# Placing the large SBUF tensors at a fixed offset modulo 512 bytes, with reordered allocations, trimmed small tensors and one added set of waits

A Trainium2 kernel in raw Bass, reviewed for correctness before it was run.

## The reference

~~~python
import numpy as np
import jax
import jax.numpy as jnp
def _softmax(x, axis=-1):
    return jax.nn.softmax(x, axis=axis)
def _gelu(x):
    return jax.nn.gelu(x, approximate=True)
def _silu(x):
    return jax.nn.silu(x)
def _sigmoid(x):
    return jax.nn.sigmoid(x)
def _layernorm(x, axis=-1, eps=1e-05):
    m = jnp.mean(x, axis=axis, keepdims=True)
    v = jnp.var(x, axis=axis, keepdims=True)
    return (x - m) / jnp.sqrt(v + eps)
def _scatter_add(tgt, idx, src, axis=0):
    return tgt.at[idx].add(src)
def _segment_sum(src, seg, n):
    return jax.ops.segment_sum(src, seg, n)
kernel_name = 'mk_decoder_postln_d1_seqx_r4_6032bb'
def setup_inputs(seed: int=0):
    np.random.seed(seed)
    _w = jnp.asarray
    def _rec_inputs():
        import jax
        import jax.numpy as jnp
        _rk = jax.random.key(seed)
        x = -0.000125 + 0.9999 * jax.random.normal(jax.random.fold_in(_rk, 1), (4, 512, 512), jnp.float32)
        _lenS = 512 - jax.random.randint(jax.random.fold_in(_rk, 7), (4,), 0, max(1, 512 // 4) + 1, jnp.int32)
        _lenS2 = 512 - jax.random.randint(jax.random.fold_in(_rk, 8), (4,), 0, max(1, 512 // 4) + 1, jnp.int32)
        itok_BxS_13_99985 = jax.random.randint(jax.random.fold_in(_rk, 11), (4, 512), 13, 99986, jnp.int32)
        _ctx_2048P = jax.random.normal(jax.random.fold_in(_rk, 12), (4, 16, 512), jnp.float32)
        _ctx_2048c = jax.random.dirichlet(jax.random.fold_in(_rk, 512), 0.3 * jnp.ones((16,), jnp.float32), (4, 512))
        _ctx_2048t = jnp.einsum('bsk,bkd->bsd', _ctx_2048c, _ctx_2048P)
        _ctx_2048t = _ctx_2048t * jax.lax.rsqrt(jnp.mean(jnp.square(_ctx_2048t)) + 1e-12) * 0.953939
        ctx_2048 = 6.82029e-06 + 0.0200006 * (_ctx_2048t + 0.3 * jax.random.normal(jax.random.fold_in(_rk, 612), (4, 512, 512), jnp.float32))
        return (x, itok_BxS_13_99985, ctx_2048)
    x, itok_BxS_13_99985, ctx_2048 = _rec_inputs()
    def _L0_attn_setup():
        import jax, jax.numpy as jnp
        import numpy as np
        HEADS = 16
        key = jax.random.key(seed)
        ks = jax.random.split(key, 5)
        B, T, D = (2, 512, 512)
        s = 0.02
        return {'x': jax.random.normal(ks[0], (B, T, D), dtype=jnp.float32), 'Wq': jax.random.normal(ks[1], (D, D), dtype=jnp.float32) * s, 'Wk': jax.random.normal(ks[2], (D, D), dtype=jnp.float32) * s, 'Wv': jax.random.normal(ks[3], (D, D), dtype=jnp.float32) * s, 'Wo': jax.random.normal(ks[4], (D, D), dtype=jnp.float32) * s}
    _L0_attn_all = _L0_attn_setup()
    _L0_attn_in = {k: v for k, v in _L0_attn_all.items() if k in ('Wq', 'Wk', 'Wv', 'Wo')}
    del _L0_attn_all
    def _L0_xattn_setup():
        import jax, jax.numpy as jnp
        import numpy as np
        B, S, D = (4, 1024, 512)
        E = 4
        F = 2048 // E
        VOCAB = 25000
        key = jax.random.key(seed)
        k1, k2, k3, k4, k5 = jax.random.split(key, 5)
        hidden_states = jax.random.normal(k1, (B, S, D), dtype=jnp.float32)
        token_ids = jax.random.randint(k2, (B, S), 0, VOCAB, dtype=jnp.int64)
        Wg = jax.random.normal(k3, (E, F, D), dtype=jnp.float32) * 0.02
        Wu = jax.random.normal(k4, (E, F, D), dtype=jnp.float32) * 0.02
        Wd = jax.random.normal(k5, (E, D, F), dtype=jnp.float32) * 0.02
        return {'hidden_states': hidden_states, 'token_ids': token_ids, 'Wg': Wg, 'Wu': Wu, 'Wd': Wd}
    _L0_xattn_all = _L0_xattn_setup()
    _L0_xattn_in = {k: v for k, v in _L0_xattn_all.items() if k in ()}
    del _L0_xattn_all
    def _L0_ffn_setup():
        import jax, jax.numpy as jnp
        import numpy as np
        def _sparsify_2to4(h):
            B, S, I = h.shape
            g = h.reshape(B, S, I // 4, 4)
            a = jnp.abs(g)
            _, idx = jax.lax.top_k(a, 2)
            pos = jnp.arange(4)
            mask = (pos == idx[..., 0:1]) | (pos == idx[..., 1:2])
            return (g * mask.astype(g.dtype)).reshape(B, S, I)
        key = jax.random.key(seed)
        k1, k2, k3, k4 = jax.random.split(key, 4)
        B, S, H, I = (4, 512, 512, 2048)
        x = jax.random.normal(k1, (B, S, H), dtype=jnp.float32)
        w_gate = jax.random.normal(k2, (H, I), dtype=jnp.float32) / np.sqrt(H)
        w_up = jax.random.normal(k3, (H, I), dtype=jnp.float32) / np.sqrt(H)
        w_down = jax.random.normal(k4, (I, H), dtype=jnp.float32) / np.sqrt(I)
        return {'x': x, 'w_gate': w_gate, 'w_up': w_up, 'w_down': w_down}
    _L0_ffn_all = _L0_ffn_setup()
    _L0_ffn_in = {k: v for k, v in _L0_ffn_all.items() if k in ('w_gate', 'w_up', 'w_down')}
    del _L0_ffn_all
    return {'x': x, 'itok_BxS_13_99985': itok_BxS_13_99985, 'ctx_2048': ctx_2048, 'L0_attn_Wq': _L0_attn_in['Wq'], 'L0_attn_Wk': _L0_attn_in['Wk'], 'L0_attn_Wv': _L0_attn_in['Wv'], 'L0_attn_Wo': _L0_attn_in['Wo'], 'L0_ffn_w_gate': _L0_ffn_in['w_gate'], 'L0_ffn_w_up': _L0_ffn_in['w_up'], 'L0_ffn_w_down': _L0_ffn_in['w_down']}
def reference(x, itok_BxS_13_99985, ctx_2048, L0_attn_Wq, L0_attn_Wk, L0_attn_Wv, L0_attn_Wo, L0_ffn_w_gate, L0_ffn_w_up, L0_ffn_w_down):
    import jax
    import jax.numpy as jnp
    def _L0_attn_ref(x, Wq, Wk, Wv, Wo):
        import jax, jax.numpy as jnp
        import numpy as np
        HEADS = 16
        B, T, _ = x.shape
        H = HEADS
        Dh = Wq.shape[1] // H
        q = (x @ Wq).reshape(B, T, H, Dh)
        k = (x @ Wk).reshape(B, T, H, Dh)
        v = (x @ Wv).reshape(B, T, H, Dh)
        scores = jnp.einsum('bthd,bshd->bhts', q, k)
        mask = jnp.tril(jnp.ones((T, T), dtype=scores.dtype))
        scores = scores * mask
        attn = jax.nn.softmax(scores / T ** 0.5, axis=-1)
        out = jnp.einsum('bhts,bshd->bthd', attn, v).reshape(B, T, H * Dh)
        return out @ Wo
    def _L0_xattn_ref(hidden_states, token_ids, Wg, Wu, Wd):
        import jax, jax.numpy as jnp
        import numpy as np
        B, S, D = (4, 1024, 512)
        E = 4
        F = 2048 // E
        VOCAB = 25000
        tokens_per_expert = VOCAB // E
        tid = jnp.clip(token_ids, 0, VOCAB - 1)
        expert_ids = jnp.minimum(tid // tokens_per_expert, E - 1)
        out = jnp.zeros_like(hidden_states)
        for e in range(E):
            g = jax.nn.silu(jnp.einsum('bsd,fd->bsf', hidden_states, Wg[e]))
            u = jnp.einsum('bsd,fd->bsf', hidden_states, Wu[e])
            y = jnp.einsum('bsf,df->bsd', g * u, Wd[e])
            out = jnp.where((expert_ids == e)[..., None], y, out)
        return out
    def _L0_ffn_ref(x, w_gate, w_up, w_down):
        import jax, jax.numpy as jnp
        import numpy as np
        def _sparsify_2to4(h):
            B, S, I = h.shape
            g = h.reshape(B, S, I // 4, 4)
            a = jnp.abs(g)
            _, idx = jax.lax.top_k(a, 2)
            pos = jnp.arange(4)
            mask = (pos == idx[..., 0:1]) | (pos == idx[..., 1:2])
            return (g * mask.astype(g.dtype)).reshape(B, S, I)
        h = jax.nn.silu(jnp.einsum('bsh,hi->bsi', x, w_gate)) * jnp.einsum('bsh,hi->bsi', x, w_up)
        h_sparse = _sparsify_2to4(h)
        return jnp.einsum('bsi,ih->bsh', h_sparse, w_down)
    x = _layernorm(x + _L0_attn_ref(x, L0_attn_Wq, L0_attn_Wk, L0_attn_Wv, L0_attn_Wo), axis=-1)
    x = _layernorm(x + _L0_xattn_ref(x, itok_BxS_13_99985, ctx_2048, ctx_2048, ctx_2048), axis=-1)
    x = _layernorm(x + _L0_ffn_ref(x, L0_ffn_w_gate, L0_ffn_w_up, L0_ffn_w_down), axis=-1)
    return x
_drawn_inputs = setup_inputs
def setup_inputs(seed=0):
    import zlib
    import numpy as np
    out = dict(_drawn_inputs(seed))
    spreads = {}
    factors = {'L0_attn_Wq': 8.0, 'L0_attn_Wk': 8.0, 'L0_attn_Wv': 3.335, 'L0_attn_Wo': 3.335}
    for name, (base, spread) in spreads.items():
        noise = np.random.default_rng([zlib.crc32(name.encode()), seed]).standard_normal(out[name].shape)
        drawn = base * np.exp(spread * noise) if base else spread * noise
        out[name] = jnp.asarray(drawn.astype(out[name].dtype))
    for name, factor in factors.items():
        out[name] = (out[name] * factor).astype(out[name].dtype)
    return out
~~~

## The kernel before

This version passed the check below.

Parts that the change does not touch are left out, as marked.

~~~python
from contextlib import ExitStack
import concourse.bass as bass
from concourse import mybir
F32 = mybir.dt.float32
F32R = mybir.dt.float32r
BF16 = mybir.dt.bfloat16
F16 = mybir.dt.float16
I32 = mybir.dt.int32
ALU = mybir.AluOpType
ACT = mybir.ActivationFunctionType
AX = mybir.AxisListType
P = 128
HEADS = 16
EPS = 1e-5
NEG = -3.0e38
def wait_apart(eng, passed, waits):
    for sem, value in waits:
        eng.wait_ge(sem, value)
    eng.sem_inc(passed, 1)
def matmul3(pe, out, a, b, steps, first=0, last=None):
    chain = [(k, i, j) for k in range(steps) for i, j in ((0, 0), (0, 1), (1, 0))]
    last = len(chain) if last is None else last
    for n in range(first, last):
        k, i, j = chain[n]
        ins = pe.matmul(out, a(k, i), b(k, j), start=(n == 0), stop=(n == len(chain) - 1))
    return ins
def attention(nc, w_dram, w_split, stacks, ident, idx_all, x_t, x_raw, s_xraw, x_rows,
              sorted_rows, s_sc, route, context, scratch, B, T, D):
    KT = D // P
    NB = T // P
    HD = D // HEADS
    SLOTS = P // HD
    HPT = P // HD
    NM = D // P
    UPH = NB - 1
    UPM = HPT * UPH
    UPB = NM * UPM
    AHEAD_S, AHEAD_MAX, AHEAD_HI, AHEAD_LO, AHEAD_V = 3, 2, -1, -1, -2
    RP = 4
    scale = 1.0 / float(T) ** 0.5
    wh, wl = w_split
    with ExitStack() as ctx:
        def sb(name, shape, dt):
            return ctx.enter_context(nc.sbuf_tensor(name, shape, dt))
        def sem(name):
            return ctx.enter_context(nc.semaphore(name))
        x_turned = x_raw[:, :].rearrange("p (k t) -> p k t", k=KT)
        x_res = x_raw[:, :].rearrange("p (r d) -> p r d", r=NB)
        x_hl = [sb("x_hi", [P, KT, T], F32R), sb("x_lo", [P, KT, T], F32R)]
        qk_hl = [[sb(f"{n}_{h}", [P, T], F32R) for h in ("hi", "lo")] for n in "qk"]
        stack_all = stacks[:, 0:4 * HPT * T].rearrange("p (s i h t) -> p s i h t", s=2, i=2, h=HPT)
        stack = [[stack_all[:, side, i] for i in range(2)] for side in range(2)]
        V0, V1, V2, ONE, VW = HD, 2 * HD, 0, 3 * HD, 3 * HD + 2
        v3 = sb("v3", [P, NB, HEADS, VW], BF16)
        v_rest = [sb(f"v_rest{i}", [P, D], F32) for i in range(2)]
        v_tail = sb("v_tail", [P, NB - 1, D], F32)
        probs = [sb(f"probs{i}", [P, T], F32) for i in range(RP)]
        pt_hi = [sb(f"pt_hi{i}", [P, T], F16) for i in range(RP)]
        pt_lo = [sb(f"pt_lo{i}", [P, T], F16) for i in range(RP)]
        o_raw = sb("o_raw", [P, NB, HEADS, HD], F32)
        o_part = [sb(f"o_part{i}", [P, NB, VW], F32) for i in range(2)]
        o_tmp = [sb(f"o_tmp{i}", [P, NB - 1, HPT, HD], F32) for i in range(2)]
        ot_hl = [[sb(f"ot_{h}{i}", [P, KT, P], F32R) for i in range(2)] for h in ("hi", "lo")]
        mask = sb("mask", [P, T], F32)
        minus_one = sb("minus_one", [P, 1], F32)
        eps = sb("ln1_eps", [P, 1], F32)
        ones_bf = sb("ones_bf", [P, P], BF16)
        smax = sb("smax", [P, NB, HEADS], F32)
        nmax = sb("nmax", [P, NB, HEADS], F32)
        rsum = sb("rsum", [P, NB, HEADS], F32)
        c_up = sb("c_up", [P, NB, HEADS], F32)
        n_up = sb("n_up", [P, NB, HEADS], F32)
        den = sb("den", [P, NB, HEADS], F32)
        den2 = sb("den2", [P, NB, HEADS], F32)
        rinv = sb("rinv", [P, NB, HEADS], F32)
        z = [sb(f"z{i}", [P, D], F32) for i in range(NB)]
        s_pad = sem("s_pad")
        def quarters(t):
            return t.rearrange("p (k n) -> p k n", k=KT)
        head, rest = slice(0, P), slice(P, D)
        v_raw = [probs[k][:, :] for k in range(KT)]
        wo_raw = [z[k][:, :] for k in range(KT)]
        qk_raw = [quarters(z[0][:, :]), quarters(z[1][:, :]),
                  quarters(o_raw[:, 0:NB - 1, :, :].rearrange("p r h d -> p (r h d)")),
                  quarters(v_tail[:, :, :].rearrange("p r d -> p (r d)"))]
        s_x0 = [sem(f"s_x0{k}") for k in range(KT)]
# ... lines 87 to 94 left out
        issued = sb("issued", [P, 1], F32)
        ln = LayerNorm(nc, ctx, "ln1", D)
        bank = [ctx.enter_context(nc.psum_tensor(f"bank{i}", [P, 512], F32)) for i in range(8)]
        S, TP, OB, PJ = bank[0:3], bank[3:5], bank[5:7], bank[7]
        VB, OT, WB = bank[0:4], bank[5:7], (bank[4], bank[7])
        SF = [(bank[3], bank[5], bank[6])] + [(bank[3],) * 3] * (B - 1)
        SR, TR, OR = len(S), len(TP), len(OB)
# ... lines 102 to 154 left out
        G_AHEAD = 4
# ... lines 156 to 158 left out
        LAST_ROW_AT = 2
        SPLIT_FROM, SPLIT_TO = 21, 30
        LAST = B - 1
        LB = (PJ, S[0], S[1], S[2])
        turn_at = {25: 0, 33: 1, 46: 2}
        MOST, ALL = 3 * (KT - 1), 3 * KT
# ... lines 165 to 171 left out
        ALONE = HEADS - 1
        def sum_parts(eng, side, b, c):
            part = [o_part[c % 2][:, :, i:i + HD] for i in (V0, V1, V2)]
            n = 3 * (b if side else b * ALONE + c)
            eng.wait_ge(s_oe, b * HEADS + c + 1)
            eng.tensor_tensor(part[1], part[1], part[2], ALU.add).then_inc(s_os[side], 1)
            eng.tensor_copy(rsum[:, :, c:c + 1], o_part[c % 2][:, :, ONE:ONE + 1]).then_inc(s_os[side], 1)
            eng.wait_ge(s_os[side], PRIMED + n + 1)
            eng.tensor_tensor(o_raw[:, :, c, :], part[0], part[1], ALU.add).then_inc(s_os[side], 1)
        def norm_heads(eng, side, b, m):
            per_batch = (NM - 1, 1)[side]
# ... lines 183 to 211 left out
        PRIMED = 1
# ... lines 213 to 217 left out
        NCONST = 6 + NB
        @block.gpsimd
        def _(pool):
# ... lines 221 to 224 left out
            def v_last(b, j):
                pool.wait_ge(s_v1, b * NB + j + 1)
                pool.tensor_tensor(v3[:, j, :, V2:V2 + HD], v_rest[j % 2][:, :].rearrange("p (h d) -> p h d", d=HD),
                                   v3[:, j, :, V1:V1 + HD], ALU.subtract).then_inc(s_v2, 1)
            pool.sem_inc(s_os[0], PRIMED)
            pool.sem_inc(s_os[1], PRIMED)
# ... lines 231 to 295 left out
        def _(sp):
# ... lines 297 to 304 left out
            def stack_in(b, g):
# ... lines 306 to 309 left out
                for slot, half in enumerate(order):
                    sp.dma_start(stack[side][m % 2][slot * HD:(slot + 1) * HD, :, :].bitcast(F32),
                                 scratch[side][half].rearrange("(h r) t -> r h t", r=HD)).then_inc(s_st[side], 16)
            def stack_up(b, g):
                halves_out(b, g)
# ... lines 315 to 358 left out
        def _(pe):
# ... lines 360 to 394 left out
            def values(b, u):
                m, h, rows = units[u]
                c = m * HPT + h
                if u % UPH == 0 and c >= OR:
                    pe.wait_ge(s_oe, b * HEADS + c - OR + 1)
                pe.wait_ge(s_lo, b * UPB + u + 1)
                for r, place in places_of(rows)[0]:
# ... lines 402 to 407 left out
                ins.then_inc(s_pv, 1)
            def v_product(j, fresh=False, steps=range(KT)):
                for k0 in steps:
                    if fresh:
# ... lines 412 to 525 left out
        def _(act):
# ... lines 527 to 532 left out
            def exps(b, u):
# ... lines 534 to 536 left out
                if u >= RP:
                    act.wait_ge(s_T, b * UPB + u - RP + 1)
                for r, at in places_of(rows)[0]:
                    ins = act.activation(probs[u % RP][:, at:at + cols(r)], S[u % SR][:, at:at + cols(r)], ACT.Exp,
                                         bias=nmax[:, r, c:c + 1])
                ins.then_inc(s_e, 1)
            def hi(b, u):
                n = places_of(units[u][2])[1]
                act.wait_ge(s_T, b * UPB + u + 1)
                if u >= RP:
                    act.wait_ge(s_pv, b * UPB + u - RP + 1)
                act.activation(pt_hi[u % RP][:, 0:n], TP[u % TR][:, 0:n], ACT.Copy).then_inc(s_hi, 1)
            def x_split(b, k):
                if b == 0:
# ... lines 551 to 554 left out
            def v_split(b, blocks):
                for j in blocks:
                    act.wait_ge(s_vp, b * NB + j + 1)
                    act.activation(v3[:, j, :, V0:V0 + HD], VB[j][:, :].rearrange("p (h d) -> p h d", d=HD), ACT.Copy).then_inc(s_v0, 1)
                for j in blocks:
                    act.wait_ge(s_vr, b * NB + j + 1)
# ... lines 561 to 659 left out
        def _(dve):
# ... lines 661 to 676 left out
            def negated(b, u):
                m, h, rows = units[u]
                c = m * HPT + h
                rs = slice(rows[-1], rows[0] + 1, 2) if len(rows) > 1 else slice(rows[0], rows[0] + 1)
                dve.wait_ge(s_mx, (b * HEADS + c) * NB + rows_done[u % UPH])
                if u in x_lo_met and b < LAST:
                    for r in rows:
# ... lines 684 to 688 left out
                else:
                    dve.tensor_scalar(nmax[:, rs, c:c + 1], smax[:, rs, c:c + 1], -1.0, None,
                                      ALU.mult).then_inc(s_nm, 1)
            def lo(b, u):
                n = places_of(units[u][2])[1]
                dve.wait_ge(s_hi, b * UPB + u + 1)
# ... lines 695 to 736 left out
            def batch(b, more):
                places = (routing, route.places(dve))[b] if b < 2 else iter(())
                for u in range(0 if b > 0 else -AHEAD_MAX, UPB - AHEAD_LO):
# ... lines 740 to 744 left out
                    if u + AHEAD_LO >= 0:
                        lo(b, u + AHEAD_LO)
                    if fresh:
                        negated(b, u + AHEAD_MAX)
# ... lines 749 to 759 left out
                if not more:
# ... lines 761 to 763 left out
                    for r in range(NB):
                        add_x(b, r)
                        if r > 0:
                            ln.turn_round(dve, ln.shift[:, r - 1, :], b * NB + r - 1, r - 1, ln.s_sh)
                        statistics(b, r)
                    ln.turn_round(dve, None, B * NB - 1, NB - 1, None)
# ... lines 770 to 802 left out
            split_proj(0, 0)
            qk_lo(2)
            split_proj(0, 1)
            qk_lo(3)
            routing = route.chain(dve, counts[0], counts[1])
            for j in range(NB):
                v_split(0, (j,))
                if j == 0:
                    next(routing)
            next(routing)
            split_proj(0, 2)
            dve.wait_ge(s_const, NCONST)
            for b in range(B):
                batch(b, b < B - 1)
class LayerNorm:
    def __init__(self, nc, ctx, name, D, ring=4):
        self.D = D
        sb = lambda n, shape: ctx.enter_context(nc.sbuf_tensor(f"{name}_{n}", shape, F32))
        self.stats = sb("stats", [P, ring, 6])
        self.mv = sb("mv", [P, ring, 2])
        self.var = sb("var", [P, ring, 1])
        self.r = sb("r", [P, ring, 1])
        self.half = sb("half", [P, 1])
        self.s_half = ctx.enter_context(nc.semaphore(f"{name}_s_half"))
        self.s_passed = [ctx.enter_context(nc.semaphore(f"{name}_s_passed{i}")) for i in range(2)]
        self.s_st = ctx.enter_context(nc.semaphore(f"{name}_s_stats"))
        self.s_mv = ctx.enter_context(nc.semaphore(f"{name}_s_mv"))
        self.s_ve = ctx.enter_context(nc.semaphore(f"{name}_s_ve"))
        self.s_r = ctx.enter_context(nc.semaphore(f"{name}_s_r"))
        self.minus = sb("minus", [P, ring, 1])
        self.shift = sb("moved", [P, ring, 1])
        self.s_nm = ctx.enter_context(nc.semaphore(f"{name}_s_minus"))
        self.s_sh = ctx.enter_context(nc.semaphore(f"{name}_s_sh"))
    def start(self, pool):
        pool.memset(self.half[:, :], -0.5).then_inc(self.s_half, 1)
    def statistics(self, dve, z, s_z, z_count, n, i):
        dve.wait_ge(s_z, z_count)
        dve.bn_stats(self.stats[:, i, :], z[:, :]).then_inc(self.s_st, 1)
        wait_apart(dve, self.s_passed[0], [(self.s_st, n + 1)])
        dve.bn_aggr(self.mv[:, i, :], self.stats[:, i, :]).then_inc(self.s_mv, 1)
    def scale(self, dve, z, out, n, i, s_out):
        dve.wait_ge(self.s_r, n + 1)
        dve.tensor_scalar(out[:, :], z[:, :], self.mv[:, i, 0:1], self.r[:, i, :], ALU.subtract,
                          ALU.mult).then_inc(s_out, 1)
    def root(self, act, eps, n, i):
        act.wait_ge(self.s_mv, n + 1)
        act.activation(self.var[:, i, :], self.mv[:, i, 1:2], ACT.Sqrt, bias=eps).then_inc(self.s_ve, 1)
    def turn_round(self, dve, shift, n, i, s_shift):
        dve.wait_ge(self.s_ve, n + 1)
        dve.reciprocal(self.r[:, i, :], self.var[:, i, :]).then_inc(self.s_r, 1)
        if shift is None:
            return
        dve.wait_ge(self.s_r, n + 1)
        dve.scalar_tensor_tensor(out=shift, in0=self.mv[:, i, 0:1], scalar=-1.0, in1=self.r[:, i, :],
                                 op0=ALU.mult, op1=ALU.mult).then_inc(s_shift, 1)
    def scale_act(self, act, z, out, shift, n, i, s_shift, shift_count, s_out):
        act.wait_ge(s_shift, shift_count)
        act.activation(out, z, ACT.Identity, scale=self.r[:, i, :], bias=shift).then_inc(s_out, 1)
    def rstd(self, pool, n, i, shifted=True):
        wait_apart(pool, self.s_passed[1], [(self.s_mv, n + 1)])
        pool.tensor_scalar(self.var[:, i, :], self.mv[:, i, 1:2], EPS, None, ALU.add).then_inc(self.s_ve, 1)
        if shifted:
            pool.tensor_scalar(self.minus[:, i, :], self.mv[:, i, 0:1], -1.0, None, ALU.mult).then_inc(self.s_nm, 1)
        pool.wait_ge(self.s_ve, n + 1)
        pool.tensor_tensor(self.r[:, i, :], self.var[:, i, :], self.half[:, :], ALU.pow).then_inc(self.s_r, 1)
        if shifted:
            pool.wait_ge(self.s_nm, n + 1)
            pool.wait_ge(self.s_r, n + 1)
            pool.tensor_tensor(self.shift[:, i, :], self.minus[:, i, :], self.r[:, i, :],
                               ALU.mult).then_inc(self.s_sh, 1)
class Route:
    def __init__(self, nc, ctx, tok_src, idx_all, tile_expert, slot_idx, place_idx, N, E, VOCAB):
        NT = N // P
        NS = NT + E - 1
        self.NT, self.NS, self.E, self.per_expert = NT, NS, E, VOCAB // E
        self.N, self.tok_src, self.idx_all, self.tile_expert = N, tok_src, idx_all, tile_expert
        self.slot_idx, self.place_idx = slot_idx, place_idx
        def sb(name, shape, dt=F32):
            return ctx.enter_context(nc.sbuf_tensor(name, shape, dt))
        self.tok = sb("tok_sb", [P, NT], I32)
        self.tok_f = sb("tok_f", [P, NT])
        self.ge = sb("ge", [P, E + 1, NT])
# ... lines 885 to 889 left out
        self.rank = sb("rank", [P, E, NT])
        self.n_pad = sb("n_pad", [P, E], I32)
        self.n_tiles = sb("n_tiles", [P, E], I32)
        self.n_rows = sb("n_rows", [P, E], I32)
        self.rows_f = sb("rows_f", [P, E])
        self.base = sb("base", [P, E])
        self.at = sb("at", [P, E, NT])
        self.at2 = sb("at2", [P, E, NT])
        self.pos = sb("pos", [P, NT])
        self.tile_i = sb("tile_i", [P, NS], I32)
        self.tile_f = sb("tile_f", [P, NS])
        self.past = sb("past", [P, E - 1, NS])
        self.expert_f = sb("expert_f", [P, NS])
        self.slot_i = sb("slot_i", [P, NS], I32)
        self.slot_f = sb("slot_f", [P, NS])
        self.shift = sb("shift", [P, NS])
# ... lines 906 to 912 left out
        self.s_place = ctx.enter_context(nc.semaphore("s_place"))
        self.s_tok, self.s_c, self.s_v, self.s_m = [ctx.enter_context(nc.semaphore(n))
# ... lines 915 to 923 left out
        self.s_idx_all = ctx.enter_context(nc.semaphore("s_idx_all"))
# ... lines 925 to 933 left out
    def count(self, pe, ones, inside, tiles):
# ... lines 935 to 937 left out
        pe.matmul(inside, self.before[:, :], flat, start=True, stop=True)
        pe.matmul(tiles, ones, flat, start=True, stop=True).then_inc(self.s_m, 1)
    def chain(self, dve, inside, tiles):
        E, NT = self.E, self.NT
# ... lines 942 to 1014 left out
        yield
        ready().tensor_copy(self.idx_all[:, :], self.pos[:, :]).then_inc(self.s_idx_all, 1)
    def places(self, dve):
        E, NT, NS, per, base, past = self.E, self.NT, self.NS, self.per, self.base, self.past
# ... lines 1019 to 1055 left out
        yield
        for acc, by, start in ((shift, self.gap_step, gap), (end, self.stop_step, stop)):
            did(ready().tensor_scalar(acc[:, :], past[:, 0, :], by[:, 1:2], start[:, 0:1], ALU.mult, ALU.add))
            yield
# ... lines 1060 to 1064 left out
        yield
        did(ready().scalar_tensor_tensor(out=end[:, :], in0=shift[:, :], scalar=float(self.N), in1=self.valid[:, :],
                                         op0=ALU.add, op1=ALU.mult))
        yield
        did(ready().scalar_tensor_tensor(out=shift[:, :], in0=self.slot_f[:, :], scalar=float(self.N), in1=end[:, :],
                                         op0=ALU.add, op1=ALU.subtract))
        yield
        did(ready().tensor_copy(self.slot_idx[:, :], shift[:, :]))
        yield
        did(ready().tensor_tensor(at[:, :, :], at2[:, :, :], gap[:, :].unsqueeze(2).broadcast_to([P, E, NT]),
# ... lines 1075 to 1079 left out
        yield
        did(ready().tensor_copy(self.place_idx[:, :], self.pos[:, :]))
class ContextHalves:
    def __init__(self, nc, ctx, src, raw, hi, lo):
        self.src, self.raw, self.hi, self.lo = src, raw, hi, lo
        self.s_in = [ctx.enter_context(nc.semaphore(f"s_ctx{e}")) for e in range(len(raw))]
        self.s_hi = ctx.enter_context(nc.semaphore("s_mh"))
        self.s_lo = ctx.enter_context(nc.semaphore("s_ml"))
    def load(self, sp, e):
        sp.dma_start(self.raw[e], self.src[e]).then_inc(self.s_in[e], 16)
    def cut_hi(self, act, e):
        act.wait_ge(self.s_in[e], 16)
        act.activation(self.hi[:, e], self.raw[e], ACT.Copy).then_inc(self.s_hi, 1)
    def cut_lo(self, dve, e):
        dve.wait_ge(self.s_hi, e + 1)
        dve.tensor_tensor(self.lo[:, e], self.raw[e], self.hi[:, e].bitcast(F32), ALU.subtract).then_inc(self.s_lo, 1)
class FfnWeights:
    RING = 4
    def __init__(self, nc, ctx, D, J):
        KT = D // P
        self.raw = [ctx.enter_context(nc.sbuf_tensor(f"fw_raw{i}", [P, D], F32)) for i in range(self.RING)]
        self.gate_up = [[ctx.enter_context(nc.sbuf_tensor(f"{n}_{h}", [P, J, KT, P], F32R)) for h in ("hi", "lo")]
                        for n in ("wg", "wu")]
        self.s_raw = [ctx.enter_context(nc.semaphore(f"s_fraw{i}")) for i in range(self.RING)]
        self.s_hi = ctx.enter_context(nc.semaphore("s_ph"))
        self.s_lo = ctx.enter_context(nc.semaphore("s_pl"))
    def place(self, i, half):
        return self.gate_up[i % 2][half][:, i // 2, :, :].rearrange("p k n -> p (k n)")
    def load(self, sp, n, i, src):
        if not isinstance(n, int) or n >= self.RING:
            sp.wait_ge(self.s_lo, n - self.RING + 1)
        sp.dma_start(self.raw[i % self.RING][:, :], src).then_inc(self.s_raw[i % self.RING], 16)
    def cut_hi(self, act, n, i, dst):
        act.wait_ge(self.s_raw[i % self.RING], (n - i % self.RING) * (16 // self.RING) + 16)
        act.activation(dst, self.raw[i % self.RING][:, :], ACT.Copy).then_inc(self.s_hi, 1)
    def cut_lo(self, dve, n, i, dst, hi):
        dve.wait_ge(self.s_hi, n + 1)
        dve.tensor_tensor(dst, self.raw[i % self.RING][:, :], hi.bitcast(F32), ALU.subtract).then_inc(self.s_lo, 1)
def late(nc, big, x2, context, ident, tile_expert, slot_idx, place_idx, sorted_rows, s_sc, ordered_rows, order_dram, weights,
         gate, up, down, out_rows, N, E, D, I):
    KT = D // P
    NS = N // P + E - 1
    RING = weights.RING
    RR = 4
    J = 4
    TW = 512
    RW = TW // P
    CH = J * P
    NCH = I // CH
    NR = N // TW
    NT = N // P
    GUP, DP = 2 * J, J
    PIECES = GUP + DP
    LINKS = 11
    EARLY = NS - 8
    TURN = NS - RW
    m_hl = [context.hi, context.lo]
    src = sorted_rows.rearrange("(t p) d -> t p d", p=P)
    blocks = ordered_rows[0:N, :].rearrange("(r i p) d -> r p i d", p=P, i=RW)
    xt = [b[:, 0:KT * N].rearrange("p (k n) -> p k n", k=KT) for b in big]
    with ExitStack() as ctx:
        def sb(name, shape, dt=F32, at=ctx):
            return at.enter_context(nc.sbuf_tensor(name, shape, dt))
        def sem(name):
            return ctx.enter_context(nc.semaphore(name))
        ln2 = LayerNorm(nc, ctx, "ln2", D)
        ln3 = LayerNorm(nc, ctx, "ln3", D, 8)
        token = sb("token", [P, NT], I32)
        order = sb("order", [P, NT], I32)
        eps = sb("eps", [P, 1])
        root_of_eps = sb("root_of_eps", [P, 1])
        sums, minus_mean, squares, spread = [sb(f"ln3_{x}", [P, RW, 1]) for x in ("sums", "minus_mean", "squares", "spread")]
        shift = sb("ln3_shift", [P, 2 * RW])
        hs = [sb(f"hs_{x}", [P, J, TW], F32R) for x in ("hi", "lo")]
        fsg = [sb(f"fsg{i}", [P, TW]) for i in range(2)]
        h0 = sb("h0", [P, J, TW])
        with ExitStack() as ectx:
            ext = [[sb(f"xt_{h}{i}", [P, KT, P], F32R, ectx) for i in range(2)] for h in ("hi", "lo")]
            gt = [[sb(f"gt_{h}{i}", [P, KT, P], F32R, ectx) for i in range(2)] for h in ("hi", "lo")]
            rows = [sb(f"rows{i}", [P, D], F32, ectx) for i in range(RR)]
            z = [sb(f"ez{i}", [P, D], F32, ectx) for i in range(2)]
            y = [sb(f"y{i}", [P, D], F32, ectx) for i in range(2)]
            sg = [sb(f"sg{i}", [P, D], F32, ectx) for i in range(2)]
            gu = [sb(f"gu{i}", [P, D], F32, ectx) for i in range(2)]
        wd = [sb(f"wd_{h}", [P, J, D], F32R) for h in ("hi", "lo")]
        mag = sb("mag", [P, J, TW])
        h = [h0, sb("h1", [P, J, TW])]
        wins = sb("wins", [P, J, TW], BF16)
        beats = sb("beats", [P, 6, TW], BF16)
        wg, wu = weights.gate_up
        bank = [ctx.enter_context(nc.psum_tensor(f"f_bank{i}", [P, 512], F32)) for i in range(8)]
        XB, EU, EG, EY = bank[0:2], bank[2:4], bank[4:6], bank[6:8]
        GB, UB, YB = bank[0:2], bank[2:4], bank[4:8]
# ... lines 1173 to 1203 left out
        def chunks(eng, body):
            body(0, True, False)
            with eng.Fori(1, NCH - 1) as c:
                body(c, False, False)
            body(NCH - 1, False, True)
        def landed(n):
            return [(s_yd[0], (n // 2 + 1) * 16), (s_yd[1], (n + 1) // 2 * 16)]
        turned_at = {v + 1: RW + 2 * v for v in range(J + 2)}
# ... lines 1212 to 1222 left out
        def _(sp):
# ... lines 1224 to 1227 left out
            def block_in(r):
                for s, value in landed(r * RW + RW - 1 + E - 1):
                    sp.wait_ge(s, value)
                sp.dma_start(x2[:, r * RW:(r + 1) * RW, :], blocks[r]).then_inc(s_in[r], 16)
            def step(n, q, where):
# ... lines 1233 to 1263 left out
        def _(pool):
# ... lines 1265 to 1275 left out
            pool.memset(eps[:, :], EPS).then_inc(s_eps, 1)
            pool.iota(token[:, :], [[P, NT]], base=0, channel_multiplier=1).then_inc(s_tok, 1)
            for n in range(NS):
                ln2.rstd(pool, n, n % 4, False)
                place(n)
            wait_apart(pool, s_passed, [(s_tok, 1), (s_acc, 2 * RW)])
            for t in range(NT):
                pool.indirect_dma_start(order_dram, bass.IndirectOffsetOnAxis(place_idx[:, t:t + 1], 0),
                                        token[:, t:t + 1], None).then_inc(s_order, 16)
            wait_apart(pool, s_passed, [(s_order, NT * 16)])
            pool.dma_start(order[:, :], order_dram.rearrange("(t p) a -> p (t a)", p=P),
                           allow_slow_non_contiguous=True).then_inc(s_order_in, 16)
            wait_apart(pool, s_passed, [(s_order_in, 16)])
            for r in range(NR - 2):
# ... lines 1290 to 1293 left out
            def rstd_of_squares(n):
# ... lines 1295 to 1297 left out
                pool.wait_ge(s_rs, 3 * n + 1)
                pool.tensor_tensor(ln3.r[:, i, :], spread[:, n, :], ln3.half[:, :], ALU.pow).then_inc(s_rs, 1)
                pool.wait_ge(s_rs, 3 * n + 2)
                pool.tensor_tensor(shift[:, n:n + 1], minus_mean[:, n, :], ln3.r[:, i, :], ALU.mult).then_inc(s_rs, 1)
            for pair in range(RW // 2):
                for n in (2 * pair, 2 * pair + 1):
# ... lines 1304 to 1425 left out
        def _(act):
# ... lines 1427 to 1532 left out
            for t in range(NT - RW, NT):
                ln3.root(act, eps[:, :], t - RW, t % 8)
                if t > NT - RW:
                    normed(t - 1)
            normed(NT - 1)
        @block.vector
        def _(dve):
            def lo(dst_hl, banks, i, s_in, s_out, n):
                dve.wait_ge(s_in, n + 1)
                dve.tensor_tensor(dst_hl[1][i][:, :, :].rearrange("p k t -> p (k t)"), banks[i][:, :],
                                  dst_hl[0][i][:, :, :].rearrange("p k t -> p (k t)").bitcast(F32),
                                  ALU.subtract).then_inc(s_out, 1)
            def add(n, q):
# ... lines 1546 to 1548 left out
                dve.tensor_tensor(z[q % 2][:, :], EY[q % 2][:, :], rows[q][:, :], ALU.add).then_inc(s_ez, 1)
                ln2.statistics(dve, z[q % 2], s_ez, n + 1, n, q)
            def norm(n, q):
                if later(n, 2):
                    dve.wait_ge(s_yd[q % 2], (n - q % 2) * 8)
                ln2.scale(dve, z[q % 2], y[q % 2], n, q, s_ye)
            def step(n, q, where):
                i = q % 2
# ... lines 1557 to 1560 left out
                if where < 2 and later(n, 1):
                    lo(ext, XB, 1 - i, s_eh, s_el, n + 1)
                if isinstance(n, int) and n >= TURN:
                    turned_lo(n - TURN)
                if where > 0:
                    add(n - 1, (q + 3) % 4)
                lo(gt, EG, i, s_gh, s_gl, n)
                if where > 0:
                    norm(n - 1, (q + 3) % 4)
# ... lines 1570 to 1578 left out
            def product(c, v):
# ... lines 1580 to 1582 left out
                dve.wait_ge(s_sg, n + 1)
                rr = c * NR + r
                if j == 0 and later(rr, 2):
                    dve.wait_ge(s_hh, rr - 1)
                elif j == 0 and rr == 1:
                    for s, value in landed(NS - 1):
                        dve.wait_ge(s, value)
                dve.tensor_tensor(h[r % 2][:, j, :], UB[v % 2][:, :], fsg[v % 2][:, :], ALU.mult).then_inc(s_h, 1)
            def pair(x, i, j, tw):
                return x[:, i:j + 1:j - i, tw]
            def compare(c, r, half=None):
                n, tw = c * NR + r + (half or 0), tokens(half)
                dve.wait_ge(s_mag, n + 1)
                if isinstance(n, int) and n == 0:
                    dve.wait_ge(s_gT, NS)
                for i, at in ((0, 0), (1, 3), (2, 5)):
                    w = J - 1 - i
                    dve.tensor_tensor(beats[:, at:at + w, tw],
                                      mag[:, i:i + 1, tw].broadcast_to([P, w, tw.stop - tw.start]),
                                      mag[:, i + 1:J, tw], ALU.is_ge).then_inc(s_ch, 1)
                dve.wait_ge(s_ch, LINKS * n + 3)
            def choose(c, r, half=None):
                n, tw = c * NR + r + (half or 0), tokens(half)
                hr = h[r % 2]
                b01, b02, b03, b12, b13, b23 = range(6)
                dve.tensor_tensor(pair(wins, 0, 3, tw), pair(beats, b01, b03, tw), pair(beats, b02, b13, tw),
                                  ALU.add).then_inc(s_ch, 1)
                dve.tensor_tensor(wins[:, 1, tw], beats[:, b12, tw], beats[:, b13, tw], ALU.add).then_inc(s_ch, 1)
                dve.tensor_tensor(wins[:, 2, tw], beats[:, b02, tw], beats[:, b12, tw], ALU.add).then_inc(s_ch, 1)
                dve.wait_ge(s_ch, LINKS * n + 6)
                dve.tensor_tensor(pair(wins, 0, 3, tw), pair(wins, 0, 3, tw), pair(beats, b03, b23, tw),
# ... lines 1614 to 1630 left out
            def rounded(t):
                n = t - (NT - 2 * RW)
                ln3.turn_round(dve, shift[:, n:n + 1], t - RW, t % 8, s_shift)
            def add_with_sum(c, r, ts):
                n = c * NR + r
# ... lines 1636 to 1651 left out
            def statistics(c, r, t):
                ln3.statistics(dve, x2[:, r * RW + t, :], s_acc, RW * (c * NR + r) + t + 1, r * RW + t, (r * RW + t) % 8)
            def norm_rows(r):
                for t in range(RW):
                    rows = x2[:, r * RW + t, :]
                    ln3.scale(dve, rows, rows, r * RW + t, (r * RW + t) % 8, s_x3)
            def body(c, first, last):
                for v in range(NR * J):
# ... lines 1660 to 1686 left out
            context.cut_lo(dve, 2)
            lo(ext, XB, 0, s_eh, s_el, 0)
            context.cut_lo(dve, 3)
            lo(ext, XB, 1, s_eh, s_el, 1)
            tiles(dve, step)
            for p in range(RING, 2 * RING):
# ... lines 1693 to 1704 left out
            for t in range(RW):
                at = NT - RW + t
                add_up(*last, False, (t,))
                ln3.statistics(dve, x2[:, at, :], s_acc, RW * ((NCH - 1) * NR + NR - 1) + t + 1, at - RW, at % 8)
                if t > 0:
                    rounded(at - 1)
            rounded(NT - 1)
def build(nc, x, x_t, tok, ctx_t, wq, wk, wv, wo, gate, up, down, out):
    B, T, D = x.shape
    N = B * T
    E = ctx_t.shape[0]
    I = down.shape[0]
    VOCAB = 25000
    KT = D // P
    NB = T // P
    NS = N // P + E - 1
    def scratch(name, shape):
        return nc.dram_tensor(name, shape, F32, kind="Internal").ap()
    qk_dram = [[scratch(f"{n}_{h}_dram", [P, T]) for h in ("hi", "lo")] for n in "qk"]
    sorted_rows = scratch("sorted_dram", [NS * P, D])
    ordered_rows = scratch("ordered_dram", [N + NS * P, D])
    order_dram = nc.dram_tensor("order_dram", [N, 1], I32, kind="Internal").ap()
    with ExitStack() as ctx:
        def sb(name, shape, dt):
            return ctx.enter_context(nc.sbuf_tensor(name, shape, dt))
        def sem(name):
            return ctx.enter_context(nc.semaphore(name))
        ident = sb("ident", [P, P], F32)
        idx_all = sb("idx_all", [P, N // P], I32)
        tile_expert = sb("tile_expert", [P, NS], I32)
        slot_idx = sb("slot_idx", [P, NS], I32)
        place_idx = sb("place_idx", [P, N // P], I32)
        s_xraw = sem("s_xraw")
        s_sc = sem("s_sc")
        big = [sb(f"big_{h}", [P, max(E * KT * D, KT * N)], F32R) for h in ("hi", "lo")]
        with nc.sbuf_tensor("w_qk", [P, 4, KT, D], F32R) as w_qk_tile:
            w_qk = w_qk_tile[:, :, :, :]
        rows_kept = sb("rows_kept", [P, N // P, D], F32)
        hi_lo = [b[:, 0:E * KT * D].rearrange("p (e k n) -> p e k n", e=E, k=KT) for b in (big[1], big[0])]
        context = ContextHalves(nc, ctx, ctx_t.rearrange("e (k p) n -> e p k n", p=P),
                                [rows_kept[:, e * KT:(e + 1) * KT, :] for e in range(E)], *hi_lo)
        x2 = rows_kept[:, :, :]
        with ExitStack() as actx:
            x_raw = actx.enter_context(nc.sbuf_tensor("x_raw", [P, KT * T], F32))
            w_vo = big[0][:, 0:4 * KT * D].rearrange("p (i k n) -> p i k n", i=4, k=KT)
            w_split = [[w_qk[:, i], w_qk[:, 2 + i], w_vo[:, i], w_vo[:, 2 + i]] for i in range(2)]
            x_t = x_t.rearrange("b (k p) t -> b p k t", p=P)
            w_dram = [w.rearrange("(k p) n -> p k n", p=P) for w in (wq, wk, wv, wo)]
            attention(nc, w_dram, w_split, big[1], ident, idx_all, x_t, x_raw, s_xraw,
                      x.rearrange("b (r p) d -> b p r d", p=P), sorted_rows, s_sc,
                      Route(nc, actx, tok, idx_all, tile_expert, slot_idx, place_idx, N, E, VOCAB), context, qk_dram, B, T, D)
        weights = FfnWeights(nc, ctx, D, 4)
        late(nc, big, x2, context, ident, tile_expert, slot_idx, place_idx, sorted_rows, s_sc, ordered_rows, order_dram,
             weights, gate, up, down.rearrange("(c p j) n -> c p j n", p=P, j=4), out.rearrange("b t d -> (b t) d"),
             N, E, D, I)
def kernel(x, itok_BxS_13_99985, ctx_2048, L0_attn_Wq, L0_attn_Wk, L0_attn_Wv, L0_attn_Wo, L0_ffn_w_gate,
# ... lines 1761 to 1781 left out
    }
    nc = bacc.Bacc("TRN2", target_bir_lowering=False, num_devices=1)
    aps = [nc.dram_tensor(n, a.shape, mybir.dt.from_np(a.dtype), kind="ExternalInput").ap()
           for n, a in arrays.items()]
    out = nc.dram_tensor("out", x.shape, F32, kind="ExternalOutput").ap()
# ... lines 1787 to 1790 left out
~~~

## The change

The change starts many of the large SBUF tensors of both phases at 128 bytes past a multiple of 512. `go_home` inserts small filler tensors, and the allocations are regrouped so that tensors whose sizes are multiples of 512 follow one another. The filler is paid for by dropping the unused `minus` and `shift` of the second and third LayerNorm and by letting `order` share `token`'s memory. The filler before the expert buffers moves them against the FFN buffers that reuse their space, so `compare` also waits until the expert output rows have left.

~~~diff
--- before.py
+++ after.py
@@ -16,8 +16,13 @@
 def wait_apart(eng, passed, waits):
     for sem, value in waits:
         eng.wait_ge(sem, value)
     eng.sem_inc(passed, 1)
+HOME = 128
+def go_home(nc, ctx, name):
+    short = (HOME - (nc.sbuf_base + 31) // 32 * 32) % 512
+    if short:
+        ctx.enter_context(nc.sbuf_tensor(name, [P, short // 4], F32))
 def matmul3(pe, out, a, b, steps, first=0, last=None):
     chain = [(k, i, j) for k in range(steps) for i, j in ((0, 0), (0, 1), (1, 0))]
     last = len(chain) if last is None else last
     for n in range(first, last):
@@ -45,23 +50,24 @@
         def sem(name):
             return ctx.enter_context(nc.semaphore(name))
         x_turned = x_raw[:, :].rearrange("p (k t) -> p k t", k=KT)
         x_res = x_raw[:, :].rearrange("p (r d) -> p r d", r=NB)
+        go_home(nc, ctx, "in_front_of_x")
         x_hl = [sb("x_hi", [P, KT, T], F32R), sb("x_lo", [P, KT, T], F32R)]
+        probs = [sb(f"probs{i}", [P, T], F32) for i in range(RP)]
+        o_raw = sb("o_raw", [P, NB, HEADS, HD], F32)
+        ot_hl = [[sb(f"ot_{h}{i}", [P, KT, P], F32R) for i in range(2)] for h in ("hi", "lo")]
         qk_hl = [[sb(f"{n}_{h}", [P, T], F32R) for h in ("hi", "lo")] for n in "qk"]
         stack_all = stacks[:, 0:4 * HPT * T].rearrange("p (s i h t) -> p s i h t", s=2, i=2, h=HPT)
         stack = [[stack_all[:, side, i] for i in range(2)] for side in range(2)]
         V0, V1, V2, ONE, VW = HD, 2 * HD, 0, 3 * HD, 3 * HD + 2
         v3 = sb("v3", [P, NB, HEADS, VW], BF16)
         v_rest = [sb(f"v_rest{i}", [P, D], F32) for i in range(2)]
         v_tail = sb("v_tail", [P, NB - 1, D], F32)
-        probs = [sb(f"probs{i}", [P, T], F32) for i in range(RP)]
         pt_hi = [sb(f"pt_hi{i}", [P, T], F16) for i in range(RP)]
         pt_lo = [sb(f"pt_lo{i}", [P, T], F16) for i in range(RP)]
-        o_raw = sb("o_raw", [P, NB, HEADS, HD], F32)
         o_part = [sb(f"o_part{i}", [P, NB, VW], F32) for i in range(2)]
         o_tmp = [sb(f"o_tmp{i}", [P, NB - 1, HPT, HD], F32) for i in range(2)]
-        ot_hl = [[sb(f"ot_{h}{i}", [P, KT, P], F32R) for i in range(2)] for h in ("hi", "lo")]
         mask = sb("mask", [P, T], F32)
         minus_one = sb("minus_one", [P, 1], F32)
         eps = sb("ln1_eps", [P, 1], F32)
         ones_bf = sb("ones_bf", [P, P], BF16)
@@ -814,9 +820,9 @@
             dve.wait_ge(s_const, NCONST)
             for b in range(B):
                 batch(b, b < B - 1)
 class LayerNorm:
-    def __init__(self, nc, ctx, name, D, ring=4):
+    def __init__(self, nc, ctx, name, D, ring=4, shifted=True):
         self.D = D
         sb = lambda n, shape: ctx.enter_context(nc.sbuf_tensor(f"{name}_{n}", shape, F32))
         self.stats = sb("stats", [P, ring, 6])
         self.mv = sb("mv", [P, ring, 2])
@@ -828,10 +834,11 @@
         self.s_st = ctx.enter_context(nc.semaphore(f"{name}_s_stats"))
         self.s_mv = ctx.enter_context(nc.semaphore(f"{name}_s_mv"))
         self.s_ve = ctx.enter_context(nc.semaphore(f"{name}_s_ve"))
         self.s_r = ctx.enter_context(nc.semaphore(f"{name}_s_r"))
-        self.minus = sb("minus", [P, ring, 1])
-        self.shift = sb("moved", [P, ring, 1])
+        if shifted:
+            self.minus = sb("minus", [P, ring, 1])
+            self.shift = sb("moved", [P, ring, 1])
         self.s_nm = ctx.enter_context(nc.semaphore(f"{name}_s_minus"))
         self.s_sh = ctx.enter_context(nc.semaphore(f"{name}_s_sh"))
     def start(self, pool):
         pool.memset(self.half[:, :], -0.5).then_inc(self.s_half, 1)
@@ -1096,8 +1103,9 @@
 class FfnWeights:
     RING = 4
     def __init__(self, nc, ctx, D, J):
         KT = D // P
+        go_home(nc, ctx, "in_front_of_weights")
         self.raw = [ctx.enter_context(nc.sbuf_tensor(f"fw_raw{i}", [P, D], F32)) for i in range(self.RING)]
         self.gate_up = [[ctx.enter_context(nc.sbuf_tensor(f"{n}_{h}", [P, J, KT, P], F32R)) for h in ("hi", "lo")]
                         for n in ("wg", "wu")]
         self.s_raw = [ctx.enter_context(nc.semaphore(f"s_fraw{i}")) for i in range(self.RING)]
@@ -1141,20 +1149,21 @@
         def sb(name, shape, dt=F32, at=ctx):
             return at.enter_context(nc.sbuf_tensor(name, shape, dt))
         def sem(name):
             return ctx.enter_context(nc.semaphore(name))
-        ln2 = LayerNorm(nc, ctx, "ln2", D)
-        ln3 = LayerNorm(nc, ctx, "ln3", D, 8)
+        ln2 = LayerNorm(nc, ctx, "ln2", D, shifted=False)
+        ln3 = LayerNorm(nc, ctx, "ln3", D, 8, shifted=False)
         token = sb("token", [P, NT], I32)
-        order = sb("order", [P, NT], I32)
+        order = token
         eps = sb("eps", [P, 1])
         root_of_eps = sb("root_of_eps", [P, 1])
         sums, minus_mean, squares, spread = [sb(f"ln3_{x}", [P, RW, 1]) for x in ("sums", "minus_mean", "squares", "spread")]
         shift = sb("ln3_shift", [P, 2 * RW])
         hs = [sb(f"hs_{x}", [P, J, TW], F32R) for x in ("hi", "lo")]
         fsg = [sb(f"fsg{i}", [P, TW]) for i in range(2)]
         h0 = sb("h0", [P, J, TW])
         with ExitStack() as ectx:
+            go_home(nc, ectx, "in_front_of_ext")
             ext = [[sb(f"xt_{h}{i}", [P, KT, P], F32R, ectx) for i in range(2)] for h in ("hi", "lo")]
             gt = [[sb(f"gt_{h}{i}", [P, KT, P], F32R, ectx) for i in range(2)] for h in ("hi", "lo")]
             rows = [sb(f"rows{i}", [P, D], F32, ectx) for i in range(RR)]
             z = [sb(f"ez{i}", [P, D], F32, ectx) for i in range(2)]
@@ -1594,8 +1603,10 @@
                 n, tw = c * NR + r + (half or 0), tokens(half)
                 dve.wait_ge(s_mag, n + 1)
                 if isinstance(n, int) and n == 0:
                     dve.wait_ge(s_gT, NS)
+                    for s, value in landed(NS - 1):
+                        dve.wait_ge(s, value)
                 for i, at in ((0, 0), (1, 3), (2, 5)):
                     w = J - 1 - i
                     dve.tensor_tensor(beats[:, at:at + w, tw],
                                       mag[:, i:i + 1, tw].broadcast_to([P, w, tw.stop - tw.start]),
@@ -1728,19 +1739,20 @@
         def sb(name, shape, dt):
             return ctx.enter_context(nc.sbuf_tensor(name, shape, dt))
         def sem(name):
             return ctx.enter_context(nc.semaphore(name))
+        go_home(nc, ctx, "in_front_of_ident")
         ident = sb("ident", [P, P], F32)
-        idx_all = sb("idx_all", [P, N // P], I32)
-        tile_expert = sb("tile_expert", [P, NS], I32)
-        slot_idx = sb("slot_idx", [P, NS], I32)
-        place_idx = sb("place_idx", [P, N // P], I32)
         s_xraw = sem("s_xraw")
         s_sc = sem("s_sc")
         big = [sb(f"big_{h}", [P, max(E * KT * D, KT * N)], F32R) for h in ("hi", "lo")]
         with nc.sbuf_tensor("w_qk", [P, 4, KT, D], F32R) as w_qk_tile:
             w_qk = w_qk_tile[:, :, :, :]
         rows_kept = sb("rows_kept", [P, N // P, D], F32)
+        idx_all = sb("idx_all", [P, N // P], I32)
+        tile_expert = sb("tile_expert", [P, NS], I32)
+        slot_idx = sb("slot_idx", [P, NS], I32)
+        place_idx = sb("place_idx", [P, N // P], I32)
         hi_lo = [b[:, 0:E * KT * D].rearrange("p (e k n) -> p e k n", e=E, k=KT) for b in (big[1], big[0])]
         context = ContextHalves(nc, ctx, ctx_t.rearrange("e (k p) n -> e p k n", p=P),
                                 [rows_kept[:, e * KT:(e + 1) * KT, :] for e in range(E)], *hi_lo)
         x2 = rows_kept[:, :, :]
~~~

## The check

The check is the build for the chip, then a run in the instruction-level simulator with its race detector on. The run must end, and the outputs must be finite and agree with the reference within bounds. The ways it can end:

A. it passes
B. a data race: two accesses to the same memory (SBUF, PSUM or DRAM) that nothing orders, a PSUM bank conflict among them
C. a semaphore race: a wait that different increments can meet, or an increment or clear that is not ordered with a wait and can change what the wait sees
D. deadlock or hang: instructions wait on each other for ever, whether the build finds the cycle, the simulator stops, or the run times out
E. NaN or inf turns up in an output or on the way
F. wrong values: finite, but they differ from the reference by more than the check allows
G. a read of memory that was never written or still holds another tile's data, or an access out of bounds
H. the build refuses the kernel: no space, an operand or instruction that the hardware rules do not allow, or a check of the builder such as low-precision accumulation
I. the chip stops the program with an error

## The review, before the run

No arithmetic changes. The risk lies in space, in tensors that share addresses, and in order.

**Space.** Assume an initial base of 0 modulo 512.
- The first filler is 128 bytes. `ident` takes 512, `big` 65536, `rows_kept` 32768 and the four index tensors 64+96+96+64, which ends at 99264 (448 mod 512).
- The weights' filler is 192 bytes and the weights take 40960. The small late tensors now take 864. `hs`, `fsg` and `h0` take 28672, and `wd` through `beats` take 43008.
- The end is 212960. The Trainium skill's SBUF page gives about 208 KiB usable, which is 212992.
- It fits, with next to nothing to spare. Without the 192 bytes saved it would not.
- Attention's visible tensors leave about 6 KiB for `Route` and filler. The visible part of `Route` is about 2.2 KiB.

**`w_qk` under `rows_kept`.** Both are 32768 bytes, so the index tensors now behind `rows_kept` do not fall on `w_qk`.

**Expert buffers under FFN buffers.** The region begins at 480 mod 512, so the filler before `ext` is 160 bytes. Each FFN buffer from `wd_lo` on now also covers the last 160 bytes of the buffer before its old partner.
- `wd_lo` covers the tail of `ext` lo1, last read by PE in tile 17. DVE has already passed the later tiles' results in `add`. `wd_hi` ends at 8192 and `gt` begins at 8352, so ACT's writes gain no PE-read neighbour.
- `mag` covers the tail of `gt` lo1, also tile 17. It needs `h`, and `product` comes after DVE has consumed the expert result of tile 17.
- `h1` covers the tail of `rows3`, last used by tile 15. The existing `landed(NS - 1)` wait at `rr == 1` precedes its first write.
- `wins` covers the tail of `y1`, which the scatter DMA reads. This is the new DMA hazard. `compare` at `n == 0` now waits for `landed(NS - 1)`, and `choose`, which writes `wins`, follows on the same engine.
- `beats` covers the tail of `sg1`, read by DVE itself before `gu`. The kept `s_gT, NS` wait covers `gu`.

**Counts.** NS is 19. `landed(18)` asks 160 of `s_yd[0]` (ten even tiles) and 144 of `s_yd[1]` (nine odd tiles). These are final totals, so no partial completion can meet them.

**Deadlock.** The new wait needs `norm(18)`, then Pool's `place(18)`. `body` follows `tiles(dve, step)`. Pool runs every `place(n)` before its own wait on `s_acc`. The tail of DVE's `step` is not shown. The same totals were already awaited at `rr == 1`, but `compare` for chunk 0, r 0 may come earlier. It closes if DVE does `add` and `norm` of tile 18 before that `compare`, which the printed code does not show.

**`order = token`.** All NT scatters read `token`. `wait_apart(pool, s_passed, [(s_order, NT * 16)])` precedes the DMA that writes `order`, and `s_order_in` precedes its use. Shapes and dtype match.

**`shifted=False`.** `ln2.rstd` passes `False`. The visible `ln3` calls use the separate `ln3_shift` tensor, and `norm_rows` needs only `mv` and `r`. A hidden `ln3.rstd` with the default argument would fail at build; nothing visible reads `ln3.shift`.

**Attention against late.**
- `fw_raw` now covers `x_raw` from byte 192 and the first 192 bytes of `Route` (`tok`, `tok_f`, the start of `ge`), all consumed long before.
- The reordering puts `probs` and `o_raw` under `gate_up`. The old layout already put `x_hi`, `x_lo` and `qk_hl` there, so the hand-over between phases must already order such engine accesses.
- If the scatter into `sorted_rows` reads attention's `z`, as appears, that stays under late `sg`, `gu`, `wins` and `beats`, written only after loads that need `s_sc`.

**Within attention.** `v_raw`, `wo_raw` and `qk_raw` are views and move with their tensors. No neighbour is addressed past its end.

**Numerics and uninitialised reads.** The fillers are never read, and every moved tensor keeps its writer and reader.

Least trust: the 160-byte shift between the `ectx` buffers and `wd`…`beats`, since the guards on `wd` and `mag` are partly hidden. The thin space margin comes next.

A 84%, B 6%, C 1%, D 2%, E 0.5%, F 1%, G 1%, H 4%, I 0.5%

Forecast: A

## The result

The version passed the check. It also gave the right result on a Trainium2 chip.

## An earlier try

An earlier version of this change failed with a data race:

~~~text
RaceCondition: Single-core race (core 0)
WRITE(wins) without proper synchronization with prior op READ(y1) that updates s_yd1 to 144, but this WRITE only waited on s_yd1 >= 128. The prior op is SDMA packets on SWDGE queue 0 (qPoolDynamic) engines 0,1,2,3,4,5,6,7,8,9,10,11,12,13,14,15 (#36 on engine 0).
Prior Instruction I-9523 :  PL DMACopy out=[dt.float32@ordered_dram_set:[[512, 4480], [1, 512]]] in=[dt.float32@y1_set:[[512, 128], [1, 512]], dt.int32@slot_idx_set+17:[[19, 128], [1, 1]], R[Pool_last_index_9521]] queue=qPoolDynamic mode=Copy oob_is_err=True cce_op=AluOpType.bypass single_packet=False ant_dge_precooked=False  update:S[s_yd1]+=16
Current Instruction I-14736 : DVE TensorTensor wait:S[s_ch]>=3 out=[dt.bfloat16@wins_set:[[2048, 128], [1536, 2], [1, 512]]] in=[dt.bfloat16@beats_set:[[3072, 128], [1024, 2], [1, 512]], dt.bfloat16@beats_set+512:[[3072, 128], [1536, 2], [1, 512]]] op=AluOpType.add  update:S[s_ch]++1
~~~

From that version to this one:

~~~diff
--- before.py
+++ after.py
@@ -13,19 +13,19 @@
 HEADS = 16
 EPS = 1e-5
 NEG = -3.0e38
 def wait_apart(eng, passed, waits):
     for sem, value in waits:
         eng.wait_ge(sem, value)
     eng.sem_inc(passed, 1)
 HOME = 128
 def go_home(nc, ctx, name):
-    short = (HOME - nc.sbuf_base) % 512
+    short = (HOME - (nc.sbuf_base + 31) // 32 * 32) % 512
     if short:
         ctx.enter_context(nc.sbuf_tensor(name, [P, short // 4], F32))
 def matmul3(pe, out, a, b, steps, first=0, last=None):
     chain = [(k, i, j) for k in range(steps) for i, j in ((0, 0), (0, 1), (1, 0))]
     last = len(chain) if last is None else last
     for n in range(first, last):
         k, i, j = chain[n]
         ins = pe.matmul(out, a(k, i), b(k, j), start=(n == 0), stop=(n == len(chain) - 1))
     return ins
@@ -1598,18 +1598,20 @@
                         dve.wait_ge(s, value)
                 dve.tensor_tensor(h[r % 2][:, j, :], UB[v % 2][:, :], fsg[v % 2][:, :], ALU.mult).then_inc(s_h, 1)
             def pair(x, i, j, tw):
                 return x[:, i:j + 1:j - i, tw]
             def compare(c, r, half=None):
                 n, tw = c * NR + r + (half or 0), tokens(half)
                 dve.wait_ge(s_mag, n + 1)
                 if isinstance(n, int) and n == 0:
                     dve.wait_ge(s_gT, NS)
+                    for s, value in landed(NS - 1):
+                        dve.wait_ge(s, value)
                 for i, at in ((0, 0), (1, 3), (2, 5)):
                     w = J - 1 - i
                     dve.tensor_tensor(beats[:, at:at + w, tw],
                                       mag[:, i:i + 1, tw].broadcast_to([P, w, tw.stop - tw.start]),
                                       mag[:, i + 1:J, tw], ALU.is_ge).then_inc(s_ch, 1)
                 dve.wait_ge(s_ch, LINKS * n + 3)
             def choose(c, r, half=None):
                 n, tw = c * NR + r + (half or 0), tokens(half)
                 hr = h[r % 2]
~~~

## Which parts matter

Each of these was run through the same check:

- the change without its part at lines 49 to 63 (from `x_hl = [sb("x_hi", [P, KT, T], F32R), sb("x_lo", [P, KT, T], F32R)]`) of the kernel before: passed the check
- the change without its part at lines 1157 to 1598 (from `ext = [[sb(f"xt_{h}{i}", [P, KT, P], F32R, ectx) for i in range(2)] fo`) of the kernel before: passed the check

## Why

The arithmetic is unchanged. What could break is who shares an address with whom, and the fillers change that.

**`wins` over `y1`: the place that decided it.** Within the shared region, the buffers under `ectx` start after the filler, while `wd` to `beats` start at the region's base.
- With no filler, `wins` begins at 8192 + 8192 + 8192 + 8192 = 32768, where `sg` begins.
- With the review's 160-byte filler, `y1` runs from 30880 to 32928. `wins` therefore covers its last 160 bytes.
- `y1` is read by the scatter DMA, so DVE's own program order does not protect it.
- By the earlier report, the highest `s_yd[1]` count DVE had waited for by then was 128, which is what `norm` asks: `dve.wait_ge(s_yd[q % 2], (n - q % 2) * 8)`. At tile 17 that is (17 − 1) × 8 = 128.
- Odd tiles 1 to 17 make nine scatters, which is 144.

The earlier try had the filler but not the added waits. It failed on exactly this: `WRITE(wins)` against `READ(y1)`, with 128 waited and 144 needed.

The old wait in `product` at `rr == 1` protects `h1`. As the earlier report shows, it did not come before the first write of `wins`.

**What now orders it.** `compare` runs `for s, value in landed(NS - 1):` at `n == 0`, before it writes `beats` and before `choose` writes `wins`. `landed(18)` asks 160 and 144, the totals for ten even and nine odd tiles. The Trainium skill's DMA page says only the full increment means all data has moved. Because these are the last totals, no later DMA can make up the count early. A wait one tile short, `landed(NS - 2)`, would still ask 144 of `s_yd[1]` but only 144 of `s_yd[0]` (not run).

**No deadlock.** DVE's waits come in the first `compare`, after `tiles(dve, step)`. Pool's `for n in range(NS):` with `place(n)` comes before its wait on `s_acc`, so that wait does not hold the scatters back. The body of `place` is left out; the run ended, which closes it.

**`order = token`.** The 16 indirect DMAs read `token`. `wait_apart(pool, s_passed, [(s_order, NT * 16)])` stands before the DMA that overwrites it. Without that wait the load could read `order_dram` before the scatters have written it (not run).

**Space.** On the review's count the late part ends at 212960 bytes, against about 208 KiB usable. Dropping `minus` and `shift` in two LayerNorms saves 128 bytes and sharing `order` saves 64. By the same count, keeping those 192 bytes would have ended past the limit (not run). The starting base and the exact limit are not shown; the build accepted the result.

**Runs with a part left out.**
- Without the attention filler and regrouping, the kernel passes. That part is harmless but not needed for a right result.
- Without the part at lines 1157 to 1598, it also passes. That removes the filler and the waits together, so it agrees with the old layout needing no extra wait.

**Not settled.** The earlier try also lacked the rounding up to 32 in `go_home`. No run shows the final rounding with the filler before `ext` but without the waits. By the visible sizes the base in front of `ext` is already a multiple of 32, so the overlap should be the same. The guards for the 160-byte overlaps of `wd_lo` and `mag` are partly left out; the printed code does not close them, and the clean race detector is what vouches for them.

## On a chip

The race detector's report above is about which semaphore count was waited for, not about a value that came out wrong. This version was also run on a Trainium2 chip and gave the right result. Whether a start of 128 modulo 512 makes anything faster is shown by nothing here.

## The review in hindsight

The review was right, and the deciding step was to lay the shifted `ectx` buffers against the FFN buffers byte by byte. It found that `wins` covers the tail of `y1`, called this "the new DMA hazard", and computed 160 and 144 for `landed(18)`. The earlier try's race report confirms the pair of buffers and the 144.

It stopped one step short of showing that the added wait was necessary. It did not work out what DVE already held: `norm` at tile 17 waits for 128, one scatter less than needed. It gave its least trust to the 160-byte shift, because the visible code could not close the guards of `wd` and `mag`; no run found a fault in those two.

## What to carry to other kernels

When a filler or reordering moves one group of buffers against another that reuses its space, recompute every overlapping pair. A shift of 160 bytes can make a buffer touch a neighbour it never met before. For each new pair, those within one engine included, compare the highest count the writer's engine has already waited for, itself or through an engine it waited for, with the count that the earlier access needs to be complete. Where DMAs share a semaphore, check whether a later one could make up that count early; the final total leaves no later one. An existing wait for the same total does not help if it comes later in program order than the new first writer.
